# VectorE helpers that split the hidden state into bf16 parts: how they name their semaphore

A Trainium2 kernel in raw Bass, reviewed for correctness before it was run.

## The reference

~~~python
import numpy as np
import jax
import jax.numpy as jnp
def _softmax(x, axis=-1):
    return jax.nn.softmax(x, axis=axis)
def _gelu(x):
    return jax.nn.gelu(x, approximate=True)
def _silu(x):
    return jax.nn.silu(x)
def _sigmoid(x):
    return jax.nn.sigmoid(x)
def _layernorm(x, axis=-1, eps=1e-05):
    m = jnp.mean(x, axis=axis, keepdims=True)
    v = jnp.var(x, axis=axis, keepdims=True)
    return (x - m) / jnp.sqrt(v + eps)
def _scatter_add(tgt, idx, src, axis=0):
    return tgt.at[idx].add(src)
def _segment_sum(src, seg, n):
    return jax.ops.segment_sum(src, seg, n)
kernel_name = 'mk_cond_resid_d1_seqx_r2_ada8de'
def setup_inputs(seed: int=0):
    np.random.seed(seed)
    _w = jnp.asarray
    def _rec_inputs():
        import jax
        import jax.numpy as jnp
        _rk = jax.random.key(seed)
        x = -1.528e-05 + 0.9999 * jax.random.normal(jax.random.fold_in(_rk, 1), (8, 1024, 512), jnp.float32)
        _lenS = 1024 - jax.random.randint(jax.random.fold_in(_rk, 7), (8,), 0, max(1, 1024 // 4) + 1, jnp.int32)
        _lenS2 = 1024 - jax.random.randint(jax.random.fold_in(_rk, 8), (8,), 0, max(1, 1024 // 4) + 1, jnp.int32)
        cond_1024 = -0.00608245 + 1.00131 * jax.random.normal(jax.random.fold_in(_rk, 11), (8, 512), jnp.float32)
        return (x, cond_1024)
    x, cond_1024 = _rec_inputs()
    def _L0_cond_setup():
        import jax, jax.numpy as jnp
        import numpy as np
        LATENT = 512
        key = jax.random.key(seed)
        k1, k2, k3, k4 = jax.random.split(key, 4)
        B, T, D = (64, 256, LATENT)
        h_t = jax.random.normal(k1, (B, D), dtype=jnp.float32)
        z = jax.random.normal(k2, (B, T, D), dtype=jnp.float32)
        bound = 1.0 / np.sqrt(2 * D)
        W = jax.random.uniform(k3, (D, 2 * D), minval=-bound, maxval=bound, dtype=jnp.float32)
        b = jax.random.uniform(k4, (D,), minval=-bound, maxval=bound, dtype=jnp.float32)
        alpha = jnp.full((D,), 0.1, dtype=jnp.float32)
        return {'h_t': h_t, 'z': z, 'W': W, 'b': b, 'alpha': alpha}
    _L0_cond_all = _L0_cond_setup()
    _L0_cond_in = {k: v for k, v in _L0_cond_all.items() if k in ('W', 'b', 'alpha')}
    del _L0_cond_all
    return {'x': x, 'cond_1024': cond_1024, 'L0_cond_W': _L0_cond_in['W'], 'L0_cond_b': _L0_cond_in['b'], 'L0_cond_alpha': _L0_cond_in['alpha']}
def reference(x, cond_1024, L0_cond_W, L0_cond_b, L0_cond_alpha):
    import jax
    import jax.numpy as jnp
    def _L0_cond_ref(h_t, z, W, b, alpha):
        import jax, jax.numpy as jnp
        import numpy as np
        LATENT = 512
        D = h_t.shape[-1]
        Wh = W[:, :D]
        Wz = W[:, D:]
        leak = 1.0 - alpha
        def step(h, z_t):
            gate = jax.nn.sigmoid(h @ Wh.T + z_t @ Wz.T + b)
            h_new = jnp.tanh(h * leak + gate * z_t)
            return (h_new, h_new)
        _, hs = jax.lax.scan(step, h_t, jnp.swapaxes(z, 0, 1))
        return jnp.swapaxes(hs, 0, 1)
    x = x + _L0_cond_ref(cond_1024, x, L0_cond_W, L0_cond_b, L0_cond_alpha)
    return x
_drawn_inputs = setup_inputs
def setup_inputs(seed=0):
    import zlib
    import numpy as np
    out = dict(_drawn_inputs(seed))
    spreads = {'L0_cond_alpha': (0.10000000149011612, 0.6)}
    factors = {'cond_1024': 3.3, 'L0_cond_b': 28.538}
    for name, (base, spread) in spreads.items():
        noise = np.random.default_rng([zlib.crc32(name.encode()), seed]).standard_normal(out[name].shape)
        drawn = base * np.exp(spread * noise) if base else spread * noise
        out[name] = jnp.asarray(drawn.astype(out[name].dtype))
    for name, factor in factors.items():
        out[name] = (out[name] * factor).astype(out[name].dtype)
    return out
~~~

## The kernel before

This version passed the check below.

~~~python
import concourse.bass as bass
from concourse import mybir
from contextlib import ExitStack
def cond_resid_kernel(nc: bass.Bass, x, h0, wh, wz, bias, alpha, y):
    fp32 = mybir.dt.float32
    bf16 = mybir.dt.bfloat16
    ALU = mybir.AluOpType
    ACT = mybir.ActivationFunctionType
    AX = mybir.AxisListType
    P = 128
    B = 8
    COLS = h0.shape[1]
    CH = COLS // B
    T = x.shape[1] // COLS
    PARTS = 3
    BLK = 16
    BODY = 2 * BLK
    BODIES = T // BODY
    WARM_UP = 40
    PIECE = BLK // CH
    assert CH == 4 and PIECE == CH and T % BODY == 0 and BODIES >= 2
    chunks = range(CH)
    def parts_of(*blocks):
        return [(j, k, w) for j, k in blocks for w in range(PARTS)]
    LEFT = [(2, 1, 2)]
    PASSES = ([p for p in parts_of((0, 0), (1, 0), (2, 0), (3, 0), (0, 1), (1, 1), (2, 1)) if p not in LEFT]
              + parts_of((0, 2), (0, 3), (1, 2), (1, 3)) + LEFT
              + parts_of((2, 2), (2, 3), (3, 1), (3, 2), (3, 3)))
    assert sorted(PASSES) == [(j, k, w) for j in chunks for k in chunks for w in range(PARTS)]
    FINAL = {j: max(i for i, p in enumerate(PASSES) if p[0] == j) for j in chunks}
    SUM_AT, GATE_AT, ARG_AT, AUX_COLS = 0, B, 3 * B, 5 * B
    def cols(j):
        return slice(j * B, (j + 1) * B)
    ctx = ExitStack()
    with ctx:
        def sb(name, shape, dt):
            return ctx.enter_context(nc.sbuf_tensor(name, shape, dt))
        def pb(name):
            return ctx.enter_context(nc.psum_tensor(name, [P, 512], fp32))
        def sem(name):
            return ctx.enter_context(nc.semaphore(name))
        w_whole = {m: sb(f"w{m}_whole", [P, CH, CH * P], fp32) for m in "zh"}
        w_rest = {m: sb(f"w{m}_rest", [P, CH, CH * P], fp32) for m in "zh"}
        w_part = {m: sb(f"w{m}_part", [P, PARTS, CH, CH * P], bf16) for m in "zh"}
        bias_s = sb("bias_s", [P, CH], fp32)
        alpha_s = sb("alpha_s", [P, CH], fp32)
        leak = sb("leak", [P, COLS], fp32)
        ident = sb("ident", [P, P], bf16)
        xpart = sb("xpart", [P, 2, PARTS, BLK, COLS], fp32)
        zu = sb("zu", [P, BODY, COLS, 2], fp32)
        zpart = sb("zpart", [P, 2, BLK, PARTS, COLS], fp32)
        hist = sb("hist", [P, BODY, PARTS, COLS], fp32)
        ybuf = sb("ybuf", [P, 2, BLK, COLS], fp32)
        aux_s = sb("aux_s", [P, AUX_COLS], fp32)
        set_bank = [pb(f"set_bank{j}") for j in chunks]
        aux = [aux_s if j == 1 else pb(f"aux_bank{j}") for j in chunks]
        in_bank = pb("in_bank")
        loaded_w = {m: [sem(f"loaded_w{m}{j}") for j in chunks] for m in "zh"}
        loaded_c = sem("loaded_c")
        loaded_x = [sem(f"loaded_x{i}") for i in range(2)]
        stored_y = [sem(f"stored_y{i}") for i in range(2)]
        zeroed = sem("zeroed")
        ident_ready = sem("ident_ready")
        w_rests = sem("w_rests")
        w_part01 = sem("w_part01")
        w_part2 = {m: sem(f"w{m}_part2") for m in "zh"}
        leak_link = sem("leak_link")
        aux_clear = sem("aux_clear")
        x_rest = sem("x_rest")
        x_split = sem("x_split")
        in_mm = sem("in_mm")
        in_full = sem("in_full")
        in_rest = sem("in_rest")
        in_split = sem("in_split")
        z_copied = sem("z_copied")
        leaked = sem("leaked")
        summed_y = sem("summed_y")
        gate_mm = [sem(f"gate_mm{j}") for j in chunks]
        pre_sum = [sem(f"pre_sum{j}") for j in chunks]
        gated = [sem(f"gated{j}") for j in chunks]
        mixed = [sem(f"mixed{j}") for j in chunks]
        h_full = [sem(f"h_full{j}") for j in chunks]
        h0_rest = sem("h0_rest")
        h_rest = [sem(f"h_rest{j}") for j in chunks]
        h_split = [sem(f"h_split{j}") for j in chunks]
        block = ctx.enter_context(nc.Block())
        def upper(ap):
            return ap.bitcast(bf16)[..., 1::2]
        def part_sets(j):
            return set_bank[j][:, 0:PARTS * B].rearrange("p (a c) -> p a c", a=PARTS)
        def gate_pairs(j):
            return aux[j][:, GATE_AT:GATE_AT + 2 * B]
        def arg_pairs(j):
            return aux[j][:, ARG_AT:ARG_AT + 2 * B]
        def w_block(m, w, j, k):
            return w_part[m][:, w, j, k * P:(k + 1) * P]
        def x_steps(at):
            return bass.ds(at * COLS, BLK * COLS)
        def input_product(s):
            m = (s + CH) % BLK
            return m // CH, m % CH, 1 if s + CH < BLK else 2
        def has_block(last, parity, ahead):
            return not last or parity + ahead < 2
        def bodies(engine_type, eng, emit):
            with nc.Fori(0, BODIES - 1, engines=(engine_type,), hint_back_edge=True) as n:
                emit(eng.snap(n * BODY), eng.snap(n * 16), False)
            emit((BODIES - 1) * BODY, (BODIES - 1) * 16, True)
        @block.sync
        def _(sp):
            def load_x(t, parity):
                sp.dma_start(xpart[:, parity, 0], x[:, x_steps(t)].rearrange("p (t c) -> p t c", c=COLS))\
                    .then_inc(loaded_x[parity], 16)
            sp.dma_start(w_whole["z"][:, 0], wz[:, 0:CH * P]).then_inc(loaded_w["z"][0], 16)
            load_x(0, 0)
            for m, w, first in (("z", wz, 1), ("h", wh, 0)):
                for j in range(first, CH):
                    sp.dma_start(w_whole[m][:, j], w[:, j * CH * P:(j + 1) * CH * P]).then_inc(loaded_w[m][j], 16)
            load_x(BLK, 1)
            def emit(t, dmas, last):
                for parity in range(2):
                    t_blk = t + parity * BLK
                    if has_block(last, parity, 2):
                        sp.wait_ge(in_mm, t_blk + BLK)
                        sp.wait_ge(z_copied, t_blk + BLK)
                        load_x(t_blk + 2 * BLK, parity)
                    sp.wait_ge(summed_y, t_blk + 2 * BLK)
                    sp.dma_start(y[:, x_steps(t_blk)].rearrange("p (t c) -> p t c", c=COLS), ybuf[:, parity])\
                        .then_inc(stored_y[parity], 16)
            bodies(mybir.EngineType.SP, sp, emit)
            for parity in range(2):
                sp.wait_ge(stored_y[parity], 16 * (1 + BODIES))
        @block.gpsimd
        def _(pool):
            pool.memset(ident[:], 0.0).then_inc(zeroed, 1)
            pool.memset(leak[:], 0.0).then_inc(leak_link, 1)
            for parity in range(2):
                pool.memset(ybuf[:, parity, 0], 0.0).then_inc(stored_y[parity], 16)
            pool.memset(ybuf[:, 0, 1], 0.0).then_inc(summed_y, BLK)
            pool.wait_ge(zeroed, 1)
            pool.affine_select(out=ident[:], in_=ident[:], compare_op=ALU.not_equal, fill=1.0, base=0,
                               pattern=[[-1, P]], channel_multiplier=1).then_inc(ident_ready, 1)
            pool.wait_ge(loaded_c, 48)
            pool.wait_ge(leak_link, 1)
            for j in chunks:
                pool.tensor_scalar(leak[:, cols(j)], leak[:, cols(j)], alpha_s[:, j:j + 1], None, ALU.add)\
                    .then_inc(leak_link, 1)
            pool.wait_ge(leak_link, 1 + CH)
            pool.tensor_scalar(leak[:], leak[:], -1.0, 1.0, ALU.mult, ALU.add).then_inc(leak_link, 1)
            pool.tensor_tensor(hist[:, BODY - 1, 1, :], hist[:, BODY - 1, 0, :], upper(hist[:, BODY - 1, 0, :]),
                               ALU.subtract).then_inc(h0_rest, 1)
            pool.wait_ge(h0_rest, 1)
            for j in chunks:
                rest = hist[:, BODY - 1, 1, cols(j)]
                pool.tensor_tensor(hist[:, BODY - 1, 2, cols(j)], rest, upper(rest), ALU.subtract)\
                    .then_inc(h_split[j], 1)
            pool.wait_ge(leak_link, 2 + CH)
            pool.tensor_tensor(zu[:, 0, :, 1], hist[:, BODY - 1, 0, :], leak[:], ALU.mult).then_inc(leaked, 1)
            for j in chunks:
                pool.wait_ge(w_rests, CH + j + 1)
                pool.tensor_tensor(w_part["h"][:, 2, j], w_rest["h"][:, j], upper(w_rest["h"][:, j]), ALU.subtract)\
                    .then_inc(w_part2["h"], 1)
            def split_input(parity, j, a):
                before = zpart[:, parity, :, a - 1, cols(j)]
                pool.tensor_tensor(zpart[:, parity, :, a, cols(j)], before, upper(before), ALU.subtract)\
                    .then_inc(in_rest if a == 1 else in_split, 4)
            def add_y(parity, q):
                at = parity * BLK + q * PIECE
                pool.tensor_tensor(ybuf[:, parity, q * PIECE:(q + 1) * PIECE, :],
                                   zu[:, at:at + PIECE, :, 0], hist[:, at:at + PIECE, 0, :],
                                   ALU.add).then_inc(summed_y, 4)
            def emit(t, dmas, last):
                for s_body in range(BODY):
                    parity, s = divmod(s_body, BLK)
                    now = t + s_body
                    q, r = divmod(s, PIECE)
                    if last and s_body == BODY - 1:
                        for j in chunks:
                            pool.wait_ge(h_full[j], now + 1)
                    elif r != 2:
                        pool.wait_ge(leaked, now + 2)
                    if r == 0 and has_block(last, parity, 1):
                        pool.wait_ge(in_full, now + BLK + 4)
                        split_input(1 - parity, q, 1)
                    if r == 1 and has_block(last, parity, 1):
                        pool.wait_ge(in_rest, now + BLK + 3)
                        split_input(1 - parity, q, 2)
                    if r == PIECE - 1:
                        if q == 0:
                            pool.wait_ge(stored_y[parity], dmas + 16)
                        add_y(parity, q)
            bodies(mybir.EngineType.Pool, pool, emit)
        @block.tensor
        def _(pe):
            def multiply_input(bank, parity, j, k):
                for w in range(PARTS):
                    for a in range(PARTS):
                        mm = pe.matmul(bank[:, 0:BLK * B], w_block("z", w, j, k),
                                       upper(xpart[:, parity, a, :, cols(k)]),
                                       start=(k == w == a == 0), stop=(k == CH - 1 and w == a == PARTS - 1))
                mm.then_inc(in_mm, 1)
            def open_step(slot):
                parity, s = divmod(slot, BLK)
                for j in chunks:
                    pe.matmul(part_sets(j), ident[:], upper(zpart[:, parity, s, :, cols(j)]),
                              start=True, stop=False, skip_group_check=True)
            pe.wait_ge(ident_ready, 1)
            for _ in range(WARM_UP):
                pe.matmul(in_bank[:, 0:P], ident[:], ident[:], start=True, stop=True)
            for n in range(CH + 1):
                parity, j = divmod(n, CH)
                if parity == 0:
                    pe.wait_ge(w_part01, j + 1)
                    pe.wait_ge(w_part2["z"], j + 1)
                if j == 0:
                    pe.wait_ge(x_split, BLK * (parity + 1))
                for k in chunks:
                    multiply_input(in_bank if parity else set_bank[j], parity, j, k)
            pe.wait_ge(in_split, BLK)
            open_step(0)
            pe.wait_ge(w_part01, 2 * CH)
            pe.wait_ge(w_part2["h"], CH)
            def emit(t, dmas, last):
                for s_body in range(BODY):
                    parity, s = divmod(s_body, BLK)
                    before = (s_body - 1) % BODY
                    now = t + s_body
                    arrived = 0
                    for i, (j, k, w) in enumerate(PASSES):
                        if k == arrived:
                            arrived += 1
                            pe.wait_ge(h_split[k], now + 1)
                        mm = pe.matmul(part_sets(j), w_block("h", w, j, k), upper(hist[:, before, :, cols(k)]),
                                       start=False, stop=(i == FINAL[j]), skip_group_check=True)
                        if i == FINAL[j]:
                            mm.then_inc(gate_mm[j], 1)
                    j, k, ahead = input_product(s)
                    if has_block(last, parity, ahead):
                        if k == 0:
                            pe.wait_ge(in_full, now + BLK + 4)
                            if j == 0:
                                pe.wait_ge(x_split, now + CH + 2 * BLK)
                        multiply_input(in_bank, (parity + ahead) % 2, j, k)
                    if not (last and s_body == BODY - 1):
                        if s == BLK - 1:
                            pe.wait_ge(in_split, now + 1 + BLK)
                        for j in chunks:
                            pe.wait_ge(pre_sum[j], now + 1)
                        open_step((s_body + 1) % BODY)
            bodies(mybir.EngineType.PE, pe, emit)
        @block.scalar
        def _(act):
            act.preload_act_table(ACT.Sigmoid)
            act.dma_start(alpha_s[:], alpha).then_inc(loaded_c, 16)
            act.dma_start(hist[:, BODY - 1, 0], h0).then_inc(loaded_c, 16)
            act.dma_start(bias_s[:], bias).then_inc(loaded_c, 16)
            def evacuate(bank, parity, j):
                nc.scalar.activation(zpart[:, parity, :, 0, cols(j)],
                                     bank[:, 0:BLK * B].rearrange("p (t b) -> p t b", b=B),
                                     ACT.Identity, bias=bias_s[:, j:j + 1]).then_inc(in_full, 4)
            def copy_z(parity, q):
                at = parity * BLK + q * PIECE
                nc.scalar.copy(zu[:, at:at + PIECE, :, 0],
                               xpart[:, parity, 0, q * PIECE:(q + 1) * PIECE, :]).then_inc(z_copied, 4)
            def copy_w(m, j):
                n = j + CH * "zh".index(m)
                act.wait_ge(loaded_w[m][j], 16)
                nc.scalar.copy(w_part[m][:, 0, j], upper(w_whole[m][:, j]))
                act.wait_ge(w_rests, n + 1)
                nc.scalar.copy(w_part[m][:, 1, j], upper(w_rest[m][:, j])).then_inc(w_part01, 1)
            for j in chunks:
                copy_w("z", j)
            act.wait_ge(loaded_c, 48)
            for n in range(CH + 1):
                act.wait_ge(in_mm, (n + 1) * CH)
                evacuate(set_bank[n] if n < CH else in_bank, n // CH, n % CH)
                if n < CH:
                    copy_w("h", n)
                    copy_z(0, n)
            def sigmoid(j, now):
                act.wait_ge(pre_sum[j], now + 1)
                nc.scalar.activation(gate_pairs(j)[:, 1::2], aux[j][:, SUM_AT:SUM_AT + B], ACT.Sigmoid)\
                    .then_inc(gated[j], 1)
            def tanh(j, slot, now):
                act.wait_ge(mixed[j], now + 1)
                nc.scalar.activation(hist[:, slot, 0, cols(j)], arg_pairs(j)[:, 1::2], ACT.Tanh)\
                    .then_inc(h_full[j], 1)
            def emit(t, dmas, last):
                for s_body in range(BODY):
                    parity, s = divmod(s_body, BLK)
                    now = t + s_body
                    sigmoid(0, now)
                    sigmoid(1, now)
                    sigmoid(2, now)
                    tanh(0, s_body, now)
                    sigmoid(3, now)
                    tanh(1, s_body, now)
                    tanh(2, s_body, now)
                    tanh(3, s_body, now)
                    j, k, ahead = input_product(s)
                    if k == CH - 1 and has_block(last, parity, ahead):
                        act.wait_ge(in_mm, now + 1 + BLK + CH)
                        evacuate(in_bank, (parity + ahead) % 2, j)
                    q, r = divmod(s, PIECE)
                    if r == 1 and has_block(last, parity, 1):
                        if q == 0:
                            act.wait_ge(loaded_x[1 - parity], dmas + parity * 16 + 16)
                        act.wait_ge(summed_y, now - 1 + PIECE)
                        copy_z(1 - parity, q)
            bodies(mybir.EngineType.Activation, act, emit)
        @block.vector
        def _(dve):
            def split_w(m, j):
                n = j + CH * "zh".index(m)
                dve.wait_ge(loaded_w[m][j], 16)
                dve.tensor_tensor(w_rest[m][:, j], w_whole[m][:, j], upper(w_whole[m][:, j]), ALU.subtract)\
                    .then_inc(w_rests, 1)
                if m == "z":
                    dve.wait_ge(w_rests, n + 1)
                    dve.tensor_tensor(w_part[m][:, 2, j], w_rest[m][:, j], upper(w_rest[m][:, j]), ALU.subtract)\
                        .then_inc(w_part2[m], 1)
            def split_x(parity, pieces, a):
                steps = slice(pieces[0] * PIECE, (pieces[-1] + 1) * PIECE)
                before = xpart[:, parity, a - 1, steps, :]
                dve.tensor_tensor(xpart[:, parity, a, steps, :], before, upper(before), ALU.subtract)\
                    .then_inc(x_rest if a == 1 else x_split, 4 * len(pieces))
            def second_part(j, slot, done):
                whole = hist[:, slot, 0, cols(j)]
                dve.tensor_tensor(hist[:, slot, 1, cols(j)], whole, upper(whole), ALU.subtract).then_inc(done, 1)
            def third_part(j, slot, done, count):
                dve.wait_ge(done, count)
                rest = hist[:, slot, 1, cols(j)]
                dve.tensor_tensor(hist[:, slot, 2, cols(j)], rest, upper(rest), ALU.subtract).then_inc(h_split[j], 1)
            def leak_times_h(slot_in, slot_out):
                dve.tensor_tensor(zu[:, slot_out, :, 1], hist[:, slot_in, 0, :], leak[:], ALU.mult).then_inc(leaked, 1)
            for j in chunks:
                dve.memset(gate_pairs(j), 0.0).then_inc(aux_clear, 1)
            def split_block_x(parity):
                dve.wait_ge(loaded_x[parity], 16)
                split_x(parity, chunks, 1)
                dve.wait_ge(x_rest, BLK * (parity + 1))
                split_x(parity, chunks, 2)
            def split_input(j):
                for a in (1, 2):
                    dve.wait_ge(in_full if a == 1 else in_rest, 4 * (j + 1))
                    before = zpart[:, 0, :, a - 1, cols(j)]
                    dve.tensor_tensor(zpart[:, 0, :, a, cols(j)], before, upper(before), ALU.subtract)\
                        .then_inc(in_rest if a == 1 else in_split, 4)
            split_w("z", 0)
            split_block_x(0)
            for j in range(1, CH):
                split_w("z", j)
            split_w("h", 0)
            split_w("h", 1)
            split_input(0)
            split_w("h", 2)
            split_block_x(1)
            split_input(1)
            split_w("h", 3)
            split_input(2)
            split_input(3)
            dve.wait_ge(aux_clear, CH)
            dve.wait_ge(z_copied, BLK)
            def sum_sets(j, now):
                dve.wait_ge(gate_mm[j], now + 1)
                dve.tensor_reduce(aux[j][:, SUM_AT:SUM_AT + B], part_sets(j).rearrange("p a c -> p c a"),
                                  AX.X, ALU.add).then_inc(pre_sum[j], 1)
            def mix(j, slot, now):
                dve.wait_ge(gated[j], now + 1)
                if j == 0:
                    dve.wait_ge(leaked, now + 1)
                dve.tensor_tensor_scan(arg_pairs(j), gate_pairs(j),
                                       zu[:, slot, cols(j), :].rearrange("p c two -> p (c two)"),
                                       0.0, ALU.mult, ALU.add).then_inc(mixed[j], 1)
            def emit(t, dmas, last):
                for slot in range(BODY):
                    parity, s = divmod(slot, BLK)
                    now = t + slot
                    end = last and slot == BODY - 1
                    def rest(j):
                        if not end:
                            dve.wait_ge(h_full[j], now + 1)
                            second_part(j, slot, h_rest[j])
                    def third(j):
                        if not end:
                            third_part(j, slot, h_rest[j], now + 1)
                    sum_sets(0, now)
                    sum_sets(1, now)
                    sum_sets(2, now)
                    mix(0, slot, now)
                    sum_sets(3, now)
                    mix(1, slot, now)
                    mix(2, slot, now)
                    rest(0)
                    mix(3, slot, now)
                    third(0)
                    rest(1)
                    rest(2)
                    third(1)
                    rest(3)
                    third(2)
                    third(3)
                    if s == BLK - 1 and not end:
                        dve.wait_ge(z_copied, now + 1 + BLK)
                    if not end:
                        leak_times_h(slot, (slot + 1) % BODY)
                    q, r = divmod(s, PIECE)
                    if has_block(last, parity, 2) and q in (1, 2):
                        if q == 1 and r == 0:
                            dve.wait_ge(loaded_x[parity], dmas + 32)
                        if q == 2:
                            dve.wait_ge(x_rest, now - s + 2 * BLK + 4 * (r + 1))
                        split_x(parity, [r], q)
            bodies(mybir.EngineType.DVE, dve, emit)
def kernel(x, cond_1024, L0_cond_W, L0_cond_b, L0_cond_alpha):
    import numpy as np
    import concourse.bacc as bacc
    from concourse.bass_utils import run_bass_kernel_spmd
    P = 128
    x, h0, W = (np.asarray(a) for a in (x, cond_1024, L0_cond_W))
    bias, alpha = np.asarray(L0_cond_b), np.asarray(L0_cond_alpha)
    B, T, D = x.shape
    CH = D // P
    def blocks(w):
        return np.ascontiguousarray(w.reshape(CH, P, CH, P).transpose(3, 0, 2, 1).reshape(P, CH * CH * P))
    arrays = {
        "x_dram": np.ascontiguousarray(x.reshape(B, T, CH, P).transpose(3, 1, 2, 0).reshape(P, T * CH * B)),
        "h0_dram": np.ascontiguousarray(h0.reshape(B, CH, P).transpose(2, 1, 0).reshape(P, CH * B)),
        "wh_dram": blocks(W[:, :D]),
        "wz_dram": blocks(W[:, D:]),
        "bias_dram": np.ascontiguousarray(bias.reshape(CH, P).T),
        "alpha_dram": np.ascontiguousarray(alpha.reshape(CH, P).T),
    }
    nc = bacc.Bacc("TRN2", target_bir_lowering=False, num_devices=1)
    args = [nc.dram_tensor(name, a.shape, mybir.dt.from_np(a.dtype), kind="ExternalInput").ap()
            for name, a in arrays.items()]
    y = nc.dram_tensor("y_dram", [P, T * CH * B], mybir.dt.float32, kind="ExternalOutput").ap()
    cond_resid_kernel(nc, *args, y)
    out = run_bass_kernel_spmd(nc, [arrays], core_ids=[0]).results[0]["y_dram"]
    return np.ascontiguousarray(np.asarray(out).reshape(P, T, CH, B).transpose(3, 1, 2, 0).reshape(B, T, D))
~~~

## The change

The kernel runs a gated recurrence of 1024 steps. Each fp32 hidden state is split into three bf16-exact parts, so that TensorE can multiply it at bf16 rate without losing precision. The change tidies the two VectorE helpers that make the second and third parts: `second_part` and `third_part` name `h_rest[j]` themselves instead of taking a semaphore argument. The step count still goes to `third_part`.

~~~diff
--- before.py
+++ after.py
@@ -322,13 +322,13 @@
                 steps = slice(pieces[0] * PIECE, (pieces[-1] + 1) * PIECE)
                 before = xpart[:, parity, a - 1, steps, :]
                 dve.tensor_tensor(xpart[:, parity, a, steps, :], before, upper(before), ALU.subtract)\
                     .then_inc(x_rest if a == 1 else x_split, 4 * len(pieces))
-            def second_part(j, slot, done):
+            def second_part(j, slot):
                 whole = hist[:, slot, 0, cols(j)]
-                dve.tensor_tensor(hist[:, slot, 1, cols(j)], whole, upper(whole), ALU.subtract).then_inc(done, 1)
-            def third_part(j, slot, done, count):
-                dve.wait_ge(done, count)
+                dve.tensor_tensor(hist[:, slot, 1, cols(j)], whole, upper(whole), ALU.subtract).then_inc(h_rest[j], 1)
+            def third_part(j, slot, count):
+                dve.wait_ge(h_rest[j], count)
                 rest = hist[:, slot, 1, cols(j)]
                 dve.tensor_tensor(hist[:, slot, 2, cols(j)], rest, upper(rest), ALU.subtract).then_inc(h_split[j], 1)
             def leak_times_h(slot_in, slot_out):
                 dve.tensor_tensor(zu[:, slot_out, :, 1], hist[:, slot_in, 0, :], leak[:], ALU.mult).then_inc(leaked, 1)
@@ -378,12 +378,12 @@
                     end = last and slot == BODY - 1
                     def rest(j):
                         if not end:
                             dve.wait_ge(h_full[j], now + 1)
-                            second_part(j, slot, h_rest[j])
+                            second_part(j, slot)
                     def third(j):
                         if not end:
-                            third_part(j, slot, h_rest[j], now + 1)
+                            third_part(j, slot, now + 1)
                     sum_sets(0, now)
                     sum_sets(1, now)
                     sum_sets(2, now)
                     mix(0, slot, now)
~~~

## The check

The check is the build for the chip, then a run in the instruction-level simulator with its race detector on. The run must end, and the outputs must be finite and agree with the reference within bounds. The ways it can end:

A. it passes
B. a data race: two accesses to the same memory (SBUF, PSUM or DRAM) that nothing orders, a PSUM bank conflict among them
C. a semaphore race: a wait that different increments can meet, or an increment or clear that is not ordered with a wait and can change what the wait sees
D. deadlock or hang: instructions wait on each other for ever, whether the build finds the cycle, the simulator stops, or the run times out
E. NaN or inf turns up in an output or on the way
F. wrong values: finite, but they differ from the reference by more than the check allows
G. a read of memory that was never written or still holds another tile's data, or an access out of bounds
H. the build refuses the kernel: no space, an operand or instruction that the hardware rules do not allow, or a check of the builder such as low-precision accumulation
I. the chip stops the program with an error

## The review, before the run

**What changed in the emitted program.** Before, `second_part(j, slot, done)` was called from one place, `second_part(j, slot, h_rest[j])`. `third_part` was also called from one place, with the same semaphore. The start-up path for `h0` does not use these helpers: Pool makes those parts itself with `h0_rest`. Now `second_part` ends in `.then_inc(h_rest[j], 1)` and `third_part` starts with `dve.wait_ge(h_rest[j], count)`. Semaphore, chunk index, count and instruction order all match the earlier version.

**Python scoping.** The risk in such a change is a stale argument or a name bound to something else.
- `j` is a parameter in both helpers, so no late binding of a loop variable occurs.
- `h_rest` is the list made beside `h_split` in the outer function, and nothing in the vector block rebinds it.
- The local `rest = hist[:, slot, 1, cols(j)]` inside `third_part` and the nested function `rest(j)` in `emit` live in different scopes.
- `done` is no longer mentioned. The calls `second_part(j, slot)` and `third_part(j, slot, now + 1)` match the new signatures.

**`h_rest[j]` counts.** At step `now`, `rest(j)` adds 1, which brings the value to `now + 1`, and `third(j)` waits for `now + 1`. The order per step is rest 0, mix 3, third 0, rest 1, rest 2, third 1, rest 3, third 2, third 3, so each third follows its own rest. The last of the 1024 steps skips both under `end`, giving 1023 increments and 1023 waits per chunk. VectorE is the only incrementer and the only waiter. The wait is needed: the VectorE page of the Trainium skill says program order alone does not make a read-after-write on that engine safe.

**`h_split[j]`.** Pool adds 1 for `h0`, and TensorE at step `now` waits for `now + 1`. VectorE's add at step 0 comes after `h_full[j]`, which depends through tanh, scan, sigmoid and reduction on TensorE having passed its first waits. The Pool and VectorE increments therefore cannot stand in for one another.

**`hist` reuse.** A slot returns after 32 steps. Parts 1 and 2 are read by TensorE in the next step, and its `gate_mm` increments gate the later steps. Part 0 is read by `add_y`, and ACT's `act.wait_ge(summed_y, now - 1 + PIECE)` bounds Pool's lag well inside 32 steps. None of this moved.

**`leaked`.** Pool gives 1 for step 0, and `leak_times_h` at step `now` brings it to `now + 2`. `mix(0, ...)` waits for `now + 1` in each step, so the counts agree.

**PSUM.** Four set banks, three aux banks and `in_bank` make eight. `aux[1]` is in SBUF. The scan takes at most one PSUM tensor, with `zu` in SBUF. `open_step` waits for all four `pre_sum[j]` before it restarts the set banks.

**Space.** SBUF use is about 104 KiB per partition: 56 KiB of weights, 12 KiB each for `xpart`, `zpart` and `hist`, 8 KiB for `zu`, 4 KiB for `ybuf`, and small tiles. That fits.

**Uninitialised reads.** `second_part` reads part 0 only after `h_full[j]`, and `third_part` reads part 1 after `h_rest[j]`. Gate pairs are cleared before the scan under `aux_clear`.

**Numerics.** Each part is the earlier one minus its upper 16 bits, with operands and ALU op unchanged. TensorE reads the same upper halves in the same pass order.

**Least trusted place.** It is the pair of rewritten semaphore references. A wrong list there, such as `h_full` or `h_split`, would race or hang, but both lines name `h_rest[j]`. With the same instruction stream as a version that passed, no route to a new failure remains.

Chances: A 98%, B 0.4%, C 0.3%, D 0.4%, E 0.1%, F 0.3%, G 0.1%, H 0.3%, I 0.1%.

Forecast: A

## The result

The version passed the check.

## Why

The edit leaves the emitted program unchanged. `second_part` had one caller, which passed `h_rest[j]` as `done`. `third_part` had one caller, which passed `h_rest[j]` and `now + 1`. Both helpers now name `h_rest[j]` themselves. The instructions, their order, the semaphore and the counts are those of the version before, which passed.

**Names.** `j` is a parameter of both helpers. `h_rest` is the list `[sem(f"h_rest{j}") for j in chunks]` from the enclosing function. The local `rest` in `third_part` and the nested function `rest(j)` in `emit` are in different scopes, and neither hides `h_rest`. `done` is gone from bodies and calls alike. A leftover `done` would have stopped the build with a name error (not run).

**Second part before third part.** At step `now`, `rest(j)` raises `h_rest[j]` from `now` to `now + 1`. After it in code order stands `dve.wait_ge(h_rest[j], count)`, with `count` equal to `now + 1`. The `end` guard skips both at the last of 1024 steps, which leaves 1023 increments and 1023 waits per chunk. VectorE alone increments and waits on this semaphore.

Small slips here would have mattered (none was run):
- With `h_split[j]` in the wait, the value is already `now + 1` at step `now`: one from Pool and `now` from earlier steps. The wait would pass at once, and no semaphore would order the read of part 1 after its write.
- With `h_full[j]` in the wait, `rest(j)` has already waited for that same value, so that wait would not order the read either.
- With a count of `now + 2`, VectorE would wait at step 0 for an increment that only its own later code makes, and the kernel would hang.
- With another semaphore in the increment of `second_part`, `h_rest[j]` would stay at 0 and the first third part would wait for ever.

**Third part before the matrix products.** `pe.wait_ge(h_split[k], now + 1)` is met by Pool's one increment for `h0` plus one per finished step. VectorE's increment at step 0 follows `h_full[j]`, which depends on products issued after TensorE's first waits. The two sources therefore cannot be confused.

**Reuse of `hist`.** Slots return after 32 steps. `summed_y` starts at 16 and grows by 4 per `add_y`. ACT's `act.wait_ge(summed_y, now - 1 + PIECE)` has its last trip at step 1005, where it needs 1008, so steps 0 to 991 are summed. The last step, 1023, overwrites the slot of step 991, which is just covered.

**PSUM.** `for j in chunks: pe.wait_ge(pre_sum[j], now + 1)` keeps `open_step` from restarting a bank that VectorE has not yet reduced.

Both versions passed. The result confirms the changed version but tests none of the slips above. It does not show how much slack the other waits have.

## On a chip

A simulator pass does not settle timing or chip-only behaviour. The kernel raises semaphores densely from several engines, and the VectorE page of the Trainium skill lists a trn2 bug in which high-rate increments from one engine can deadlock another. Whether this kernel's rate reaches that point is not run.

## The review in hindsight

The forecast was right. The deciding step was "Semaphore, chunk index, count and instruction order all match the earlier version", which rested on finding the single caller of each helper and the separate `h0` path through `h0_rest`. The counts that followed, 1023 increments against 1023 waits, agree with the code.

One statement goes further than the measurements behind it. The review says of the `h_rest[j]` wait, "The wait is needed", and cites the rule that VectorE program order does not make a read-after-write safe. The same VectorE page of the Trainium skill says that one intervening VectorE instruction also removed the stale read in its measurements. Here every third part has one after its second part: `mix(3, slot, now)` before `third(0)`, `rest(2)` before `third(1)`, `rest(3)` before `third(2)`, and `third(2)` before `third(3)`. It also says that AWS's compiler treats such a read-after-write as needing a semaphore, and this wait is that explicit ordering in the code. Whether the chip or the race detector would have objected without it is not run.

The reuse of `hist` was called "well inside 32 steps". That holds for most of the run, but in the last body the bound from the quoted wait is exact: its last trip covers steps up to 991, and step 1023 overwrites step 991. Another wait bounds Pool more tightly there: at step 1007 `pe.wait_ge(in_split, now + 1 + BLK)` needs Pool's last `split_input`, which Pool issues after the `add_y` of steps 1000 to 1003.

## What to carry to other kernels

When a change replaces a semaphore argument by a fixed name, list every caller and compare what each one passed. Check that each caller passed that very semaphore, that the name still resolves to it with the same index, and that counts and instruction order are unchanged. Then check the value the semaphore holds when the wait is reached: a neighbouring semaphore that already holds the awaited count lets the wait pass without ordering the access it stands before. Look also at the last trip, where a guarded wait stops and an earlier trip of it, or a wait on another engine, has to cover the remaining steps.
